# A change to a kernel

A Trainium2 kernel in raw Bass. Each change is traced through the code before it is run; then its result is given, and at the end why.

## The inputs

From the reference program:

~~~python
kernel_name = 'mk_conv_preact_d4_conv_nchw16_e4bbe3'
~~~

The reference program's inputs, by name, type and shape:

~~~text
x: float32 [16, 16, 256, 256]
L0_conv_weight: float32 [16, 16, 3, 3]
L1_conv_W1: float32 [4, 1, 3, 3]
L1_conv_b1: float32 [4]
L1_conv_Wred: float32 [1, 4, 1, 1]
L1_conv_bred: float32 [1]
L1_conv_Wspan: float32 [9, 1, 1, 1]
L1_conv_bspan: float32 [9]
L1_conv_W2: float32 [16, 64, 3, 3]
L1_conv_b2: float32 [16]
L1_conv_Weca: float32 [3]
L2_conv_w: float32 [16]
L2_conv_b: float32 [1]
~~~

## The kernel

This version passes the check below. Parts that the changes do not touch are left out, as marked.

~~~python
from contextlib import ExitStack
import concourse.bass as bass
from concourse import mybir
IMAGES, CHANNELS, SIDE = 16, 16, 256
FEATURES = 4
BLOCK = 8
BLOCKS = SIDE // BLOCK
HALF = BLOCKS // 2
GROUP = 8
PAD = SIDE + 2
PIXELS = SIDE * SIDE
PAIRS = BLOCKS // 2
P = 128
GROUPS = 4
ROW_N = CHANNELS * PAD
EULER = 2.718281828459045
XSLOTS = 2
WINDOW = 6
WINDOWS = 21
STEPS = (WINDOWS + 1) // 2
PARTS = 3
Y_SLOTS = 4
X_SEMS = 8
# ... lines 24 to 31 stand in the diff
def window_pairs(s):
    if s == 0:
        return [(slot, slot) for slot in range(4)]
    if s == WINDOWS - 1:
        return [(slot, 3 * s + 1 + slot) for slot in range(4)]
    return [(slot, 3 * s + slot) for slot in range(1, 4)]
# ... lines 38 to 52 stand in the diff
    ALU = mybir.AluOpType
    ACT = mybir.ActivationFunctionType
    AX = mybir.AxisListType
    ctx = ExitStack()
    with ctx:
        def sb(name, shape):
            return ctx.enter_context(nc.sbuf_tensor(name, shape, f32))
        def sem(name):
            return ctx.enter_context(nc.semaphore(name))
        xt = sb("xt", [P, XSLOTS * BLOCKS, PAD])
        rt = sb("rt", [P, 4, 2, GROUPS * PAD])
        near_t = sb("near_t", [P, RING_T, PAD])
        near_b = sb("near_b", [P, RING_B + 2, PAD])
        ft = [sb(f"ft{k}", [P, GROUPS, 2, PAD]) for k in range(2)]
        fb = [sb(f"fb{k}", [P, GROUPS, 2, SIDE]) for k in range(2)]
        ti = sb("ti", [P, GROUPS, 2, SIDE])
        qt = sb("qt", [P, GROUPS, 2, SIDE])
        n_stage = near_t[:, :, :].rearrange("p (a b) w -> p a b w", a=N_SLOTS)
        yt = sb("yt", [P, Y_SLOTS, 512])
        junk = [yt[:, k // 2, SIDE * (k % 2):SIDE * (k % 2 + 1)] for k in range(2 * Y_SLOTS)]
# ... lines 73 to 79 left out
        w2 = sb("w2", [P, 2, TAPS, 32])
        wl = sb("wl", [P, P])
        wls = sb("wls", [P, P])
        avg = sb("avg", [P, 4, P])
        ident = sb("ident", [P, P])
        bcol = sb("bcol", [P, 6])
# ... lines 86 to 88 left out
        mvh, gsh, tvh = sb("mvh", [P, 2]), sb("gsh", [P, 4]), sb("tvh", [P, 4])
        mvt, gst, tvt = sb("mvt", [P, 2]), sb("gst", [P, 4]), sb("tvt", [P, 4])
# ... lines 91 to 116 left out
        psum = ctx.enter_context(nc.psum_tensor("psum", [P, 8, 512], f32))
        small_h, small_t, small_l, small_y = psum[:, 1, :], psum[:, 0, :], psum[:, 5, :], psum[:, 3, 256:]
# ... lines 119 to 136 left out
        c_summed, c_used = sem("c_summed"), sem("c_used")
        pool_ready, logit_ready, glog_ready, gexp_ready = sem("pool_ready"), sem("logit_ready"), sem("glog_ready"), sem("gexp_ready")
        wl_ready, bias2_ready = sem("wl_ready"), sem("bias2_ready")
        z_summed, z_used = sem("z_summed"), sem("z_used")
        ext_ready, ext_turned, ext_wide, lim_ready = sem("ext_ready"), sem("ext_turned"), sem("ext_wide"), sem("lim_ready")
        coef2_ready, y_summed, y_used, y_added = sem("coef2_ready"), sem("y_summed"), sem("y_used"), sem("y_added")
        gate_ready, x2_made, leaky_made = sem("gate_ready"), sem("x2_made"), sem("leaky_made")
# ... lines 144 to 148 left out
        def need(eng, on, value):
            if value > 0:
                eng.wait_ge(on, value)
# ... lines 152 to 159 left out
        LANDED = [[landed(bottom, t) for t in range(IMAGES * STEPS)] for bottom in (False, True)]
        def loaded(t):
            return 16 * R_DMAS * sum(len(windows(v % STEPS)) for v in range(t % 2, t + 1, 2))
        def landed_n(img, j):
            dmas = [sum(len(n_parts(k, p)) for p in range(4)) for k in N_ORDER]
            place = range(j % N_SLOTS, N_PARTS, N_SLOTS)
            return 16 * (img * sum(dmas[m] for m in place) + sum(dmas[m] for m in place if m <= j))
# ... lines 167 to 171 left out
        def out_parts():
            parts = []
            for g in range(4):
                for p in range(4):
                    for r in range(2):
                        at, row = 32 * p + 16 * r, 64 * g + 16 * p + r + 1
                        if (g, p, r) == (3, 3, 1):
                            parts += [(at, 8 * g, 7, row), (at, 8 * g + 7, 1, 0)]
                        else:
                            parts += [(at, 8 * g, 8, row)]
            return parts
        OUT_PARTS = out_parts()
        def blocks(img, b, n):
            at = (img % XSLOTS) * BLOCKS + b
            return xt[:, at:at + n, 1:SIDE + 1]
# ... lines 187 to 190 left out
        def phases(features, middle, late):
            middle(None, 0)
            for i in range(IMAGES):
                features(before(i), i, following(i))
# ... lines 195 to 201 stand in the diff
            loads = [(w0[:, :, :], consts["w0"]), (same[:, :, :], consts["same"]), (w1[:, :, :], consts["w1"]), (wq[:, :], consts["wq"]),
                     (wab[:, :, :, :, :], consts["wab"]), (w2[:, :, :, :], consts["w2"]),
                     (wl[:, :], consts["wl"]), (avg[:, :, :], consts["avg"]), (ident[:, :], consts["ident"]),
                     (bcol[:, :], consts["bcol"])]
            for dst, src in loads:
                sp.dma_start(dst, src).then_inc(consts_in, 16)
            def load_x(n, k):
                need(sp, x_loaded[k % X_SEMS], (n * (PAIRS // X_SEMS) + k // X_SEMS) * 32)
                for b in (2 * k, 2 * k + 1):
                    src = x[n:n + 1, :, b * BLOCK:(b + 1) * BLOCK, :]
                    sp.dma_start(xt[:, (n % XSLOTS) * BLOCKS + b, 1:SIDE + 1],
                                 bass.AP(src.tensor, src.offset, [[SIDE, BLOCK], [PIXELS, CHANNELS], [1, SIDE]])
                                 ).then_inc(x_loaded[k % X_SEMS], 16)
            def near_top(i, d):
                t = i * STEPS + d
                sp.wait_ge(ti_made, t + 1)
                for s in windows(d):
                    for slot, pair in window_pairs(s):
                        need(sp, c_summed, i * UNITS + ((pair - RING_T) // 4 + 1 if pair >= RING_T else 0))
                        sp.dma_start(near_t[:, pair % RING_T, 1:SIDE + 1], ti[slot::4, :, s % 2, :]).then_inc(nt_loaded[t % 2], 16)
            def store_out(t, rows):
                for half in range(2):
                    sp.wait_ge(out_made[half], (t + 1) * HALF)
                for k in rows:
                    lane, b, n, row = OUT_PARTS[k]
                    at = (t % XSLOTS) * BLOCKS + b
                    dst = out[t:t + 1, :, row:, :]
                    sp.dma_start(bass.AP(dst.tensor, dst.offset, [[PIXELS, CHANNELS], [2 * SIDE, n], [1, SIDE]]),
                                 xt[lane:lane + CHANNELS, at:at + n, 1:SIDE + 1]).then_inc(out_stored, 16)
            def features(t, i, n):
                for d in range(STEPS + 1):
                    if d > 0:
                        near_top(i, d - 1)
                    if t is not None and d in OUT_STEPS:
# ... lines 236 to 260 left out
        def _(pool):
# ... lines 262 to 270 left out
            def load_r(i, d):
                t = i * STEPS + d
                need(pool, f_summed, 4 * (t - 1))
                for half in (1, 0):
                    if d < 2:
                        for j in ((range(3, 6), range(0, 3))[half] if d == 0 else range(6, N_PARTS)):
                            pool.wait_ge(n_stored[j % N_SLOTS], landed_n(i, j))
                    for s in windows(d):
                        for g in range(GROUPS):
                            src = n_scr[half * (SIDE // 2) + WINDOW * s:half * (SIDE // 2) + WINDOW * s + 10, g * GROUPS * PAD:]
                            pool.dma_start(rt[32 * g:32 * g + 30, 2 * (t % 2) + s % 2, half, 0:GROUPS * PAD - 2],
                                           bass.AP(src.tensor, src.offset, [[ROW_N, 10], [1, 3], [1, GROUPS * PAD - 2]])
                                           ).then_inc(r_loaded[half][t % 2], 16)
            def near_bottom(i, d):
                t = i * STEPS + d
                pool.wait_ge(fb_made, 2 * t + 2)
                for s in windows(d):
                    for slot, pair in window_pairs(s):
                        need(pool, c_summed, i * UNITS + ((pair - RING_B) // 4 + 1 if pair >= RING_B else 0))
                        kept = {0: [RING_B], 1: [1, RING_B + 1]}.get(pair, [pair % RING_B])
                        for at in kept:
                            pool.dma_start(near_b[:, at, 1:SIDE + 1], fb[t % 2][slot::4, :, s % 2, :]).then_inc(nb_loaded[t % 2], 16)
            def add_up(t, k):
                if k == 0:
                    nc.gpsimd.memset(acc[:, :], 0.0).then_inc(acc_added, 1)
                pool.wait_ge(acc_added, t * (PAIRS + 1) + k + 1)
                pool.wait_ge(y_added, t * PAIRS + k + 1)
                nc.gpsimd.tensor_tensor(acc[:, :].rearrange("p (b w) -> p b w", w=SIDE), acc[:, :].rearrange("p (b w) -> p b w", w=SIDE),
# ... lines 299 to 313 stand in the diff
                if t is not None:
                    pool.wait_ge(glog_ready, t + 1)
                    nc.gpsimd.tensor_tensor(gexp[:, :], euler[:, :], glog[:, :], ALU.pow).then_inc(gexp_ready, 1)
                    rstd(t, 2, tvt)
                if n is not None:
                    rstd(n, 1, tvh)
            def late(t):
                for k in range(PAIRS):
# ... lines 322 to 326 left out
        def _(pe):
            pe.wait_ge(consts_in, 160)
            pe.wait_ge(const_made, MADE)
            def group_stats(img, k, small, mv, mats):
                pe.wait_ge(stat_ready[k], img + 1)
                for m, mat in enumerate(mats):
                    last = nc.tensor.matmul(small[:, 2 * m:2 * m + 2], avg[:, mat, :], mv[:, :], start=True, stop=True)
                last.then_inc(group_ready[k], 1)
            def conv1_ready(i, d, half, turn):
                t = i * STEPS + d
                if turn == 0:
                    pe.wait_ge(r_loaded[half][t % 2], loaded(t))
                need(pe, ft_made, 2 * t + (turn if half == 0 else 0))
                need(pe, fb_made, 2 * t + (2 if half == 0 else turn))
            def conv1(i, d, half, turn, a, g):
                t = i * STEPS + d
                n = len(windows(d))
                kind = 0 if half == 0 else n == 1 and 2 or 1
                row = 32 * (2 * turn + a)
                done = nc.tensor.matmul(psum[32 * g:32 * g + 32, a, 0:SIDE * n], w1[row:row + 30, kind, :],
                                        rt[row:row + 30, 2 * (t % 2):2 * (t % 2) + n, half, g * PAD:g * PAD + SIDE], start=True, stop=True)
                if (a, g) == (1, GROUPS - 1):
                    done.then_inc(f_summed, 1)
# ... lines 350 to 359 left out
            def spans_ready(i, d, part):
                t = i * STEPS + d
# ... lines 362 to 366 left out
            def span(i, d, part, dx, g, c):
                t = i * STEPS + d
                n = len(windows(d))
                done = nc.tensor.matmul(psum[32 * c:32 * c + 32, 4 + g, 0:SIDE * n], wab[32 * g:32 * g + 32, int(n == 1), part, dx, :],
                                        ft[t % 2][32 * g:32 * g + 32, c, 0:n, dx:dx + SIDE], start=(dx == 0), stop=(dx == 2))
                if (dx, g, c) == (2, 1, GROUPS - 1):
                    done.then_inc(ab_summed, 1)
            def spans_conv1(i, d, part):
                half = 1 - part
                if d > 0:
                    spans_ready(i, d - 1, part)
                for turn in range(4):
                    first_turn, last_turn = turn == 0 and d < STEPS, turn == 3 and d < STEPS
                    if first_turn:
                        conv1_ready(i, d, half, 0)
                    if last_turn:
                        conv1_ready(i, d, half, 1)
                    for c in range(GROUPS):
                        for a in range(2):
                            if first_turn:
                                conv1(i, d, half, 0, a, c)
                            if turn > 0 and d > 0:
                                span(i, d - 1, part, turn - 1, a, c)
                            if turn < 3 and d > 0:
                                span(i, d - 1, part, turn, 2 + a, c)
# ... lines 392 to 405 stand in the diff
                    e, dx = tap // 3, tap % 3
                    rows = 32 * s
                    at = (2 * v + e + kind) % slots
                    if kind == 1 and v == 31:
                        step = RING_B + e - at
                        last = nc.tensor.matmul(bank[rows:rows + 32, :], w2[:, kind, tap, :], ring[:, at:at + step + 1:step, dx:dx + SIDE],
                                                start=(k == 0), stop=(k == TAPS - 1))
                    elif at + 1 < slots:
                        last = nc.tensor.matmul(bank[rows:rows + 32, :], w2[:, kind, tap, :], ring[:, at:at + 2, dx:dx + SIDE],
                                                start=(k == 0), stop=(k == TAPS - 1))
                    else:
                        for j, slot in enumerate((at, 0)):
                            last = nc.tensor.matmul(bank[rows:rows + 32, SIDE * j:SIDE * (j + 1)], w2[:, kind, tap, :],
                                                    ring[:, slot, dx:dx + SIDE], start=False, stop=(k == TAPS - 1 and j == 1))
                if u == UNITS - 1 and k == TAPS - 2:
                    for d in range(3):
                        nc.tensor.matmul(bank[32:64, SIDE:2 * SIDE], w2[:, 1, 3 + d, :], near_b[:, RING_B, d:d + SIDE], start=False, stop=False)
                        nc.tensor.matmul(bank[96:128, SIDE:2 * SIDE], w2[:, 0, d, :], near_t[:, 0, d:d + SIDE], start=False, stop=False)
                if k == TAPS - 1:
                    last.then_inc(c_summed, 1)
            def head_groups(n):
                group_stats(n, 0, small_h, mvh, (0,))
            def head_bias(n):
                pe.wait_ge(w0_ready, n + 1)
                for c in range(4):
                    for k in range(6):
                        last = nc.tensor.matmul(small_h[32 * c:32 * c + 32, 8:9], w0s[0:32, k, :], gsh[0:32, 0:1], start=(k == 0), stop=(k == 5))
                last.then_inc(bias0_ready, 1)
            def tail_logit(t):
                pe.wait_ge(ti_made, (t + 1) * STEPS)
                pe.wait_ge(pool_ready, t + 1)
                nc.tensor.matmul(small_t[:, 0:1], avg[:, 3, :], pooled[:, 0:1], start=True, stop=True).then_inc(logit_ready, 1)
            def tail_bias(t):
                pe.wait_ge(wl_ready, (t + 1) * 2)
                nc.tensor.matmul(small_l[:, 4:5], wl[:, :], ab[:, 1:2], start=True, stop=True).then_inc(bias2_ready, 1)
            def second(t, i, d, part):
# ... lines 442 to 457 stand in the diff
                pe.wait_ge(means_read, t + 1)
                pe.wait_ge(acc_added, (t + 1) * (PAIRS + 1))
                nc.tensor.matmul(psum[:, 3, 0:SIDE], avg[:, 2, :], acc[:, 0:SIDE], start=True, stop=False)
# ... lines 461 to 469 stand in the diff
                    spans_conv1(i, d, 1)
                    if n is not None and d == STEPS:
                        head_bias(n)
                    second(t, i, d, 1)
# ... lines 474 to 487 stand in the diff
                    pe.wait_ge(w0_ready, n + 1)
                    pe.wait_ge(x_wrapped, (n + 1) * 2)
                if g == 3 and part == 1:
                    pe.wait_ge(first_kept, n + 1)
                if part == 0:
                    need(pe, l0_used, (n * 4 + g) * 2)
                else:
                    pe.wait_ge(l0_begun, n * 4 + g + 1)
                for dx in range(3):
                    for p in range(4):
                        for c in range(4):
                            at = (n % XSLOTS) * BLOCKS + GROUP * g + 2 * p + (part and c == 3)
                            row = 32 * ((c + part) % 4)
                            weight = w0s[row:row + 32, 3 * part + dx, :]
                            dst = psum[32 * p:32 * p + 32, 4 + c, :]
                            begin, end = part == 0 and dx == 0, part == 1 and dx == 2
                            if part and (g, p, c) == (3, 3, 3):
                                nc.tensor.matmul(dst[:, 0:SIDE], weight, xt[row:row + 32, at, dx:dx + SIDE], start=begin, stop=False)
                                last = nc.tensor.matmul(dst[:, SIDE:2 * SIDE], weight, first[:, dx:dx + SIDE], start=begin, stop=end)
                            else:
                                last = nc.tensor.matmul(dst, weight, xt[row:row + 32, at:at + 2, dx:dx + SIDE], start=begin, stop=end)
# ... lines 509 to 546 stand in the diff
                pe.wait_ge(y_used, (t + 1) * PAIRS)
                groups_y(t)
                swap(t)
# ... lines 550 to 553 left out
        def _(act):
# ... lines 555 to 557 left out
            def top(i, d, turn):
                t = i * STEPS + d
                n = len(windows(d))
                act.wait_ge(f_summed, 4 * t + turn + 3)
                if turn == 0:
                    need(act, ab_summed, 2 * (t - 1))
                nc.scalar.activation(ft[t % 2][:, 2 * turn:2 * turn + 2, 0:n, 1:SIDE + 1],
                                     psum[:, 0:2, 0:SIDE * n].rearrange("p a (s w) -> p a s w", w=SIDE),
                                     ACT.Mish, bias=bcol[:, 3:4]).then_inc(ft_made, 1)
            def bottom(i, d, turn):
                t = i * STEPS + d
# ... lines 569 to 573 left out
                nc.scalar.activation(fb[t % 2][:, 2 * turn:2 * turn + 2, 0:n, :], psum[:, 0:2, 0:SIDE * n].rearrange("p a (s w) -> p a s w", w=SIDE),
                                     ACT.Mish, bias=bcol[:, 5 if n == 1 else 4:6 if n == 1 else 5]).then_inc(fb_made, 1)
            def reduced(i, d):
                t = i * STEPS + d
                n = len(windows(d))
                act.wait_ge(q_summed, t + 1)
                need(act, ab_mult, t)
                nc.scalar.activation(qt[:, :, 0:n, :], psum[:, 4:8, 0:SIDE * n].rearrange("p g (s w) -> p g s w", w=SIDE),
# ... lines 582 to 588 stand in the diff
                    if k == TAPS - 1:
                        output(i, u)
            def l0_evicted(n, g):
# ... lines 592 to 595 left out
                at = (n % XSLOTS) * BLOCKS + GROUP * g
                for c in (0, 2):
                    dst = xt[:, at:at + GROUP, 1:SIDE + 1].rearrange("p (j c) w -> p c j w", c=4)
                    nc.scalar.activation(dst[:, c:c + 2, :, :], psum[:, 4 + c:6 + c, :].rearrange("p c (j w) -> p c j w", w=SIDE),
                                         ACT.Identity, bias=nb0[:, :]).then_inc(l0_used, 1)
            def wrap(n):
                for u in range(X_SEMS):
                    act.wait_ge(x_loaded[u], (n + 1) * (PAIRS // X_SEMS) * 32)
                at = (n % XSLOTS) * BLOCKS
                b = slice(at, at + BLOCKS)
# ... lines 606 to 608 left out
                need(act, l0_summed, n * 4)
                nc.scalar.activation(first[:, :], xt[0:32, at, :], ACT.Copy).then_inc(first_kept, 1)
            def y_evicted(t, k):
                if k == 0:
# ... lines 613 to 619 stand in the diff
                for b in range(HALF, BLOCKS):
                    nc.scalar.activation(blocks(t, b, 1), blocks(t, b, 1), ACT.Identity,
                                         scale=osc[:, b:b + 1], bias=obi[:, b:b + 1]).then_inc(out_made[1], 1)
            def second(t, i, d, part):
# ... lines 624 to 630 stand in the diff
                for d in range(STEPS + 1):
                    if d < STEPS:
                        bottom(i, d, 0)
                        bottom(i, d, 1)
                    second(t, i, d, 0)
                    if d < STEPS:
# ... lines 637 to 639 left out
                    if d < STEPS:
                        reduced(i, d)
                    second(t, i, d, 2)
                    if n is not None and d == STEPS - 1:
                        wrap(n)
            def middle(t, n):
                for g in range(4):
# ... lines 647 to 657 stand in the diff
                    act.wait_ge(n_coef, n + 1)
                    for j, k in enumerate(N_ORDER):
                        if j >= N_SLOTS:
                            act.wait_ge(n_stored[j % N_SLOTS], landed_n(n, j - N_SLOTS))
                        nc.scalar.activation(n_stage[:, j % N_SLOTS, :, 1:SIDE + 1], blocks(n, 4 * k, 4),
                                             ACT.Identity, scale=sv_new[:, 2:3], bias=sv_new[:, 3:4]).then_inc(n_made, 1)
            def late(t):
                for k in range(PAIRS):
# ... lines 666 to 670 left out
        def _(dve):
# ... lines 672 to 686 left out
            def aggregate(side, img, done, bn, dst):
                dve.wait_ge(done, (img + 1) * PAIRS)
                link(side, V.bn_aggr(dst, bn[:, :, :].rearrange("p a b -> p (a b)")))
            def group_rstd(side, img, k, sets):
                small, gs, tv = ((small_h, gsh, tvh), (small_t, gst, tvt))[side]
# ... lines 692 to 713 left out
            def x_moments(n, k):
                dve.wait_ge(x_loaded[k % X_SEMS], (n * (PAIRS // X_SEMS) + k // X_SEMS + 1) * 32)
                V.bn_stats(bnx[:, k, :], blocks(n, 2 * k, 2)).then_inc(x_stats, 1)
# ... lines 717 to 728 left out
            def tail_pool(t):
                link(TAIL, V.tensor_copy(sv[:, :], sv_new[:, :]))
                dve.wait_ge(c_used, (t + 1) * UNITS)
                V.reduce_sum(pooled[:, 0:1], msum[:, :], AX.X).then_inc(pool_ready, 1)
            def tail_gate(t):
                dve.wait_ge(logit_ready, t + 1)
                V.tensor_scalar(glog[:, :], small_t[:, 0:1], -1.0 / PIXELS, None, ALU.mult).then_inc(glog_ready, 1)
# ... lines 736 to 745 left out
            def tail_weights(t):
                group_rstd(TAIL, t, 2, 1)
                V.tensor_scalar(ab[:, 1:2], gst[:, 0:1], -1.0, rs[2][:, 0:1], ALU.mult, ALU.mult).then_inc(wl_ready, 1)
                V.tensor_scalar(wls[:, :], wl[:, :], rs[2][:, 0:1], None, ALU.mult).then_inc(wl_ready, 1)
            def tail_bias(t):
                dve.wait_ge(bias2_ready, t + 1)
                link(TAIL, V.tensor_scalar(nb2[:, :], small_l[:, 4:5], bcol[:, 1:2], None, ALU.add))
            def z_extremes(t, k):
                dve.wait_ge(z_summed, t * PAIRS + k + 1)
                V.tensor_reduce(mnmx[:, 0, k:k + 1], psum[:, 2 + k % 2, :], AX.X, ALU.max).then_inc(z_used, 1)
                V.tensor_reduce(mnmx[:, 1, k:k + 1], psum[:, 2 + k % 2, :], AX.X, ALU.min).then_inc(z_used, 1)
            def limits(t):
                dve.wait_ge(z_used, (t + 1) * PAIRS * 2)
                V.tensor_reduce(lim[:, 0:1], mnmx[:, 0, :], AX.X, ALU.max)
                link(TAIL, V.tensor_reduce(lim[:, 1:2], mnmx[:, 1, :], AX.X, ALU.min))
                V.tensor_scalar(ext[:, 0:1], lim[:, 0:1], nb2[:, :], None, ALU.add)
                V.tensor_scalar(ext[:, 1:2], lim[:, 1:2], nb2[:, :], -1.0, ALU.add, ALU.mult).then_inc(ext_ready, 1)
                dve.wait_ge(ext_turned, t + 1)
                link(TAIL, V.tensor_reduce(ext_c[:, :], small_l[0:2, 8:8 + P].rearrange("p (r c) -> p c r", c=CHANNELS), AX.X, ALU.max))
                for r in range(BLOCK):
                    last = V.tensor_copy(ext_r[:, CHANNELS * r:CHANNELS * (r + 1)], ext_c[:, :])
                last.then_inc(ext_wide, 1)
                dve.wait_ge(lim_ready, t + 1)
                V.tensor_copy(lim[:, 0:1], small_l[:, 0:1])
                link(TAIL, V.tensor_scalar(lim[:, 1:2], small_l[:, 1:2], -1.0, None, ALU.mult))
                link(TAIL, V.scalar_tensor_tensor(out=lim[:, 2:4], in0=lim[:, 0:2], scalar=0.1, in1=lim[:, 0:2],
                                                  op0=ALU.mult, op1=ALU.max))
                link(TAIL, V.tensor_scalar(inv[:, :], lim[:, 2:3], lim[:, 3:4], 1e-8, ALU.subtract, ALU.add))
                link(TAIL, V.reciprocal(inv[:, :], inv[:, :]))
                V.tensor_scalar(binv[:, :], nb2[:, :], inv[:, :], None, ALU.mult)
                V.tensor_scalar(cst[:, :], lim[:, 3:4], inv[:, :], -1.0, ALU.mult, ALU.mult).then_inc(coef2_ready, 1)
            def y_added_up(t, k):
                if k == 0:
                    dve.wait_ge(coef2_ready, t + 1)
                if k < PAIRS:
                    dve.wait_ge(y_used, t * PAIRS + k + 1)
                    y = yt[:, k % Y_SLOTS, :]
                    V.scalar_tensor_tensor(out=y, in0=y, scalar=0.1, in1=y, op0=ALU.mult, op1=ALU.max).then_inc(leaky_made, 1)
                if k > 0:
                    dve.wait_ge(y_added, t * PAIRS + k)
                    V.bn_stats(bn3[:, k - 1, :], blocks(t, 2 * (k - 1), 2)).then_inc(x3_stats, 1)
                if k < PAIRS:
                    dve.wait_ge(leaky_made, t * PAIRS + k + 1)
                    V.scalar_tensor_tensor(out=blocks(t, 2 * k, 2), in0=y.rearrange("p (b w) -> p b w", w=SIDE), scalar=cst[:, :],
                                           in1=blocks(t, 2 * k, 2), op0=ALU.add, op1=ALU.add).then_inc(y_added, 1)
            def y_moments(t):
                aggregate(TAIL, t, x3_stats, bn3, mvt[:, :])
                V.scalar_tensor_tensor(out=mvt[:, 1:2], in0=mvt[:, 0:1], scalar=mvt[:, 0:1], in1=mvt[:, 1:2],
# ... lines 794 to 803 left out
            def y_sums(t):
                dve.wait_ge(rstd_ready[3], t + 1)
                link(TAIL, V.tensor_scalar(gm3[:, 2:3], gm3[:, 0:1], rs[3][:, 0:1], None, ALU.mult))
# ... lines 807 to 814 stand in the diff
                    if at % 8 == 7:
                        link(TAIL, last)
            def y_gates(t):
# ... lines 818 to 821 left out
            def out_half(t):
                for b in range(HALF):
                    V.tensor_scalar(blocks(t, b, 1), blocks(t, b, 1), osc[:, b:b + 1], obi[:, b:b + 1],
                                    ALU.mult, ALU.add).then_inc(out_made[0], 1)
            def features(t, i, n):
                for d in range(STEPS + 1):
                    if d > 0:
                        inverted(i, d - 1, 0)
                    if n is not None and d == STEPS:
                        head_weights(n)
# ... lines 832 to 853 stand in the diff
                        for k in X_STEPS.get(d - 1, ()):
                            x_moments(n, k)
                        if d == STEPS - 1:
                            head_moments(n)
                if n is not None:
                    head_bias(n)
            def l0_moments(n, g):
                for k in range(4 * g, 4 * g + 4):
                    dve.wait_ge(l0_used, (n * 4 + g + 1) * 2)
# ... lines 863 to 890 stand in the diff
                for k in range(PAIRS + 1):
                    y_added_up(t, k)
# ... lines 893 to 900 stand in the diff
                x_moments(0, k)
            head_moments(0)
            head_weights(0)
            head_bias(0)
            phases(features, middle, late)
def _weights(L0, W1, b1, Wred, bred, Wspan, bspan, W2, b2, Weca, w, b):
# ... lines 907 to 913 left out
    w2 = np.zeros((P, 2, TAPS, 32), np.float32)
    bcol = np.zeros((P, 6), np.float32)
    bcol[:, 0] = bred[0]
    bcol[:, 1] = b[0]
    for r in range(BLOCK):
        bcol[16 * r:16 * r + 16, 2] = b2
    for row in range(0, P, 32):
        for part in range(2):
            for r_in in range(2):
                for r_out in range(2):
# ... lines 924 to 926 left out
                    for dx in range(3):
                        at, to = row + 16 * r_in, 16 * r_out
                        w0[at:at + 16, 3 * part + dx, to:to + 16] = L0[:, :, 2 - dy, 2 - dx].T
                        if dy == 1 and dx == 1:
                            same[at:at + 16, 3 * part + dx, to:to + 16] = np.eye(CHANNELS)
# ... lines 932 to 934 left out
    for g in range(GROUPS):
        at = 32 * g
# ... lines 937 to 1009 left out
~~~

## The check

Each version is built for the chip and then run in the instruction-level simulator with its race detector on. The run must end, and the outputs must be finite and agree with the reference within bounds. A version can fail by a data race, a semaphore race, a deadlock, NaN or inf, wrong values, a read of memory that it has not written, or a refusal by the build. The simulator fills memory that was never written with NaN and refuses most reads of bytes that still belong to an earlier tile.

## Change 1, to the kernel above

~~~diff
--- before.py
+++ after.py
@@ -24,8 +24,10 @@
 N_SLOTS = 4
 N_PARTS = 8
 N_ORDER = (3, 4, 5, 7, 0, 1, 2, 6)
-OUT_STEPS = {4: range(0, 11), 5: range(11, 22), 6: range(22, 33)}
-X_STEPS = {7: range(0, 6), 8: range(6, 11), 9: range(11, 16)}
+OUT_STEPS = {6: range(0, 17), 7: range(17, 33)}
+X_STEPS = {8: range(0, 8), 9: range(8, 16)}
+ADD_STEPS = {0: range(0, 3), 1: range(3, 8), 2: range(8, 13), 3: range(13, 16)}
+Y_STEPS = {0: (0, 0, 2, 4), 1: (4, 6, 8, 10), 2: (10, 12, 14, 16)}
 RING_T, RING_B = 16, 18
 UNITS = 16
 TAPS = 6
@@ -38,15 +40,23 @@
 def last_window(u):
     return min((4 * u + 4) // 3, WINDOWS - 1)
 def pass_table():
+    upto = {(2, 2): 3, (3, 0): 5, (3, 1): 7, (3, 2): 9, (STEPS, 0): 76, (STEPS, 1): 80}
+    for d in range(4, STEPS):
+        for part in range(PARTS):
+            upto[d, part] = 9 * (d - 3) + 3 * (part + 1)
     table, done = {}, 0
     for d in range(STEPS + 1):
-        ready = TAPS * sum(last_window(u) // 2 + 2 <= d for u in range(UNITS))
         for part in range(PARTS):
-            upto = done + -(-(ready - done) // (PARTS - part)) if part or ready - done > TAPS else done
-            table[d, part] = [(k // TAPS, k % TAPS) for k in range(done, upto)]
-            done = upto
+            end = upto.get((d, part), done)
+            assert end <= TAPS * sum(last_window(u) // 2 + 2 + (part == 0) <= d for u in range(UNITS))
+            table[d, part] = [(k // TAPS, k % TAPS) for k in range(done, end)]
+            done = end
     rest = [(k // TAPS, k % TAPS) for k in range(done, UNITS * TAPS)]
     return table, rest
+def unit_bank(u):
+    return 2 if u < 2 else 3 - u % 2
+def y_bank(k):
+    return 2 + k % 2 if k < 10 else 3
 PASSES, REST = pass_table()
 def build(nc, x, consts, n_scr, out):
     f32 = mybir.dt.float32
@@ -195,7 +205,7 @@
                 middle(i, following(i))
             late(IMAGES - 1)
         def y_pairs(d, part):
-            return range(8 * d + (0, 2, 5)[part], 8 * d + (2, 5, 8)[part]) if d < 2 else ()
+            return range(Y_STEPS[d][part], Y_STEPS[d][part + 1]) if d in Y_STEPS else ()
         block = ctx.enter_context(nc.Block())
         @block.sync
         def _(sp):
@@ -299,15 +309,16 @@
                                         blocks(t, 2 * k, 2), ALU.add).then_inc(acc_added, 1)
             def features(t, i, n):
                 load_r(i, 0)
-                for d in range(STEPS):
+                for d in range(STEPS + 1):
                     if d + 1 < STEPS:
                         load_r(i, d + 1)
-                    if t is not None and d < 3:
-                        for k in (range(0, 6), range(6, 13), range(13, 16))[d]:
+                    if d > 0:
+                        near_bottom(i, d - 1)
+                    if t is not None and d in ADD_STEPS:
+                        for k in ADD_STEPS[d]:
                             add_up(t, k)
-                        if d == 2:
+                        if d == 3:
                             rstd(t, 3, tvt)
-                    near_bottom(i, d)
                 if n is not None:
                     rstd(n, 0, tvh)
             def middle(t, n):
@@ -392,14 +403,14 @@
                             if last_turn:
                                 conv1(i, d, half, 1, a, c)
             def conv2(i, u, k):
-                bank = psum[:, 2 + u % 2, :]
+                bank = psum[:, unit_bank(u), :]
                 if k == 0:
                     t = i * STEPS + last_window(u) // 2
                     for v in (t - 1, t):
                         if v >= 0:
                             pe.wait_ge(nt_loaded[v % 2], LANDED[0][v])
                             pe.wait_ge(nb_loaded[v % 2], LANDED[1][v])
-                    need(pe, c_used, i * UNITS + u - 1)
+                    need(pe, c_used, i * UNITS + (1 if u == 1 else u - 1))
                 for s in range(4):
                     ring, slots, kind, v = ((near_t, RING_T, 0, 2 * u + s) if s < 2 else (near_b, RING_B, 1, 2 * u + s - 2))
                     tap = (k + 3 * kind) % TAPS
@@ -442,16 +453,16 @@
                 if t is not None:
                     for k in y_pairs(d, part):
                         layer2(t, k, 1)
-                    if d == 2 and part == 0:
-                        pe.wait_ge(y_used, (t + 1) * PAIRS)
-                    if d == 2 and part == 1:
-                        groups_y(t)
-                    if d == 2 and part == 2:
-                        swap(t)
-                    if d == 3 and part == 0:
+                    if (d, part) == (4, 1):
                         pe.wait_ge(vs_made, t + 1)
                 for u, k in PASSES[d, part]:
                     conv2(i, u, k)
+                if t is not None:
+                    if (d, part) == (3, 0):
+                        pe.wait_ge(y_used, (t + 1) * PAIRS)
+                        groups_y(t)
+                    if (d, part) == (3, 2):
+                        swap(t)
             def groups_y(t):
                 group_stats(t, 3, small_y, mvt, (0, 1))
             def swap(t):
@@ -461,9 +472,10 @@
                 nc.tensor.matmul(psum[:, 3, 0:SIDE], avg[:, 2, :], acc[:, SIDE:2 * SIDE], start=False, stop=True).then_inc(swap_summed, 1)
             def features(t, i, n):
                 for d in range(STEPS + 1):
-                    spans_conv1(i, d, 0)
                     if t is not None and d == 0:
-                        limits(t)
+                        limits_conv1(t, i)
+                    else:
+                        spans_conv1(i, d, 0)
                     if n is not None and d == STEPS:
                         head_groups(n)
                     second(t, i, d, 0)
@@ -474,14 +486,24 @@
                     if d < STEPS:
                         reduce(i, d)
                     second(t, i, d, 2)
-            def limits(t):
-                layer2(t, PAIRS - 2, 0)
-                layer2(t, PAIRS - 1, 0)
+            def extremes_turned(t):
                 pe.wait_ge(ext_ready, t + 1)
                 nc.tensor.transpose(small_l[0:2, 8:8 + P], ext[:, :], ident[:, :]).then_inc(ext_turned, 1)
+            def limits(t):
                 pe.wait_ge(ext_wide, t + 1)
                 nc.tensor.matmul(small_l[:, 0:2], ext_r[:, :], ident[0:2, 0:2], start=True, stop=True).then_inc(lim_ready, 1)
                 pe.wait_ge(coef2_ready, t + 1)
+            def limits_conv1(t, i):
+                conv1_ready(i, 0, 1, 0)
+                for c in range(GROUPS):
+                    for a in range(2):
+                        conv1(i, 0, 1, 0, a, c)
+                extremes_turned(t)
+                conv1_ready(i, 0, 1, 1)
+                for c in range(GROUPS):
+                    for a in range(2):
+                        conv1(i, 0, 1, 1, a, c)
+                limits(t)
             def layer0(n, g, part):
                 if g == 0 and part == 0:
                     need(pe, ti_made, n * STEPS)
@@ -509,38 +531,40 @@
                 last.then_inc((l0_begun, l0_summed)[part], 1)
             def layer2(t, k, again):
                 if not again:
+                    if k == 0:
+                        pe.wait_ge(wl_ready, (t + 1) * 2)
                     pe.wait_ge(x2_made, t * PAIRS + k + 1)
                     need(pe, z_used, (t * PAIRS + k - 1) * 2)
                 else:
-                    need(pe, y_used, t * PAIRS + k - 1)
-                nc.tensor.matmul(psum[:, 2 + k % 2, :], wls[:, :], blocks(t, 2 * k, 2),
+                    need(pe, y_used, t * PAIRS + (k - 1 if k < 10 else k))
+                nc.tensor.matmul(psum[:, y_bank(k) if again else 2 + k % 2, :], wls[:, :], blocks(t, 2 * k, 2),
                                  start=True, stop=True).then_inc((z_summed, y_summed)[again], 1)
             def middle(t, n):
                 for g in range(4):
-                    if n is not None:
-                        layer0(n, g, 0)
-                    if t is not None and g == 3:
-                        group_stats(t, 2, small_t, mvt, (0,))
-                    if n is not None:
-                        layer0(n, g, 1)
-                    if t is not None:
-                        if g < 2:
-                            for u, k in REST[g * len(REST) // 2:(g + 1) * len(REST) // 2]:
-                                conv2(t, u, k)
-                        if g == 2:
-                            tail_logit(t)
+                    for part in range(2):
+                        if n is not None:
+                            layer0(n, g, part)
+                        if t is not None:
+                            if (g, part) == (0, 1):
+                                for u, k in REST:
+                                    conv2(t, u, k)
+                            if (g, part) == (1, 0):
+                                tail_logit(t)
+                            if (g, part) == (2, 0):
+                                group_stats(t, 2, small_t, mvt, (0,))
+                            if g == 3:
+                                layer2(t, 2 * part, 0)
+                                layer2(t, 2 * part + 1, 0)
+                if n is not None:
+                    group_stats(n, 1, small_h, mvh, (0,))
                 if t is not None:
                     if n is not None:
                         pe.wait_ge(l0_used, (n + 1) * 8)
                     tail_bias(t)
-                    layer2(t, 0, 0)
-                    layer2(t, 1, 0)
-                if n is not None:
-                    group_stats(n, 1, small_h, mvh, (0,))
-                if t is not None:
-                    for k in range(2, PAIRS - 2):
+                    for k in range(4, PAIRS):
                         layer2(t, k, 0)
             def late(t):
+                extremes_turned(t)
                 limits(t)
                 for k in range(PAIRS):
                     layer2(t, k, 1)
@@ -582,7 +606,7 @@
                                      ACT.Relu, bias=bcol[:, 0:1]).then_inc(q_made, 1)
             def output(i, u):
                 act.wait_ge(c_summed, i * UNITS + u + 1)
-                nc.scalar.activation(psum[:, 2 + u % 2, :], psum[:, 2 + u % 2, :], ACT.Mish, bias=bcol[:, 2:3],
+                nc.scalar.activation(psum[:, unit_bank(u), :], psum[:, unit_bank(u), :], ACT.Mish, bias=bcol[:, 2:3],
                                      accum_out=msum[:, u:u + 1]).then_inc(c_used, 1)
             def outputs(i, passes):
                 for u, k in passes:
@@ -613,7 +637,7 @@
                     act.wait_ge(coef2_ready, t + 1)
                 act.wait_ge(y_summed, t * PAIRS + k + 1)
                 need(act, y_added, t * PAIRS + k + 1 - Y_SLOTS)
-                nc.scalar.activation(yt[:, k % Y_SLOTS, :], psum[:, 2 + k % 2, :],
+                nc.scalar.activation(yt[:, k % Y_SLOTS, :], psum[:, y_bank(k), :],
                                      ACT.Identity, scale=inv[:, :], bias=binv[:, :]).then_inc(y_used, 1)
             def out_half(t):
                 act.wait_ge(coef3_ready, t + 1)
@@ -624,7 +648,7 @@
                 if t is not None:
                     for k in y_pairs(d, part):
                         y_evicted(t, k)
-                    if d == 4 and part == 0:
+                    if d == 6 and part == 0:
                         out_half(t)
                 outputs(i, PASSES[d, part])
             def features(t, i, n):
@@ -647,11 +671,11 @@
                     if n is not None:
                         l0_evicted(n, g)
                     if t is not None:
-                        if g < 2:
-                            outputs(t, REST[g * len(REST) // 2:(g + 1) * len(REST) // 2])
-                        if g == 2:
+                        if g == 0:
+                            outputs(t, REST)
+                        if g == 1:
                             act.wait_ge(gate_ready, t + 1)
-                        for k in ((), (), range(0, 6), range(6, PAIRS))[g]:
+                        for k in ((), range(0, 4), range(4, 9), range(9, PAIRS))[g]:
                             nc.scalar.activation(blocks(t, 2 * k, 2), blocks(t, 2 * k, 2),
                                                  ACT.Identity, scale=ad[:, 0:1], bias=ad[:, 1:2]).then_inc(x2_made, 1)
                 if n is not None:
@@ -807,8 +831,8 @@
                 dve.wait_ge(swap_summed, t + 1)
                 V.tensor_scalar(vs[:, :], psum[:, 3, 0:SIDE], gm3[:, 1:2], None, ALU.add).then_inc(vs_made, 1)
                 dve.wait_ge(vs_made, t + 1)
-            def y_dots(t, half):
-                for at in range(HALF * half, HALF * half + HALF):
+            def y_dots(t, begin, end):
+                for at in range(begin, end):
                     last = V.scalar_tensor_tensor(out=junk[at % 8].rearrange("p (b w) -> p b w", b=1), in0=blocks(t, at, 1), scalar=gm3[:, 0:1],
                                                   in1=vs[:, :].rearrange("p (b w) -> p b w", b=1), op0=ALU.add, op1=ALU.mult,
                                                   accum_out=dots[:, at:at + 1])
@@ -832,22 +856,24 @@
                     if t is not None:
                         for k in y_pairs(d, 0):
                             y_added_up(t, k)
-                        if d == 2:
+                        if d == 3:
                             y_added_up(t, PAIRS)
                             y_moments(t)
                             y_groups(t)
-                        if d == 3:
-                            y_dots(t, 0)
+                        if d == 4:
+                            y_sums(t)
+                            y_dots(t, 0, 8)
+                        if d == 5:
+                            y_dots(t, 24, 32)
                     if d > 0:
                         inverted(i, d - 1, 1)
                     if t is not None:
                         for part in range(1, PARTS):
                             for k in y_pairs(d, part):
                                 y_added_up(t, k)
-                        if d == 2:
-                            y_sums(t)
-                        if d == 3:
-                            y_dots(t, 1)
+                        if d == 4:
+                            y_dots(t, 8, 24)
+                        if d == 5:
                             y_gates(t)
                             out_half(t)
                     if n is not None:
@@ -863,28 +889,27 @@
                     V.bn_stats(bn1[:, k, :], blocks(n, 2 * k, 2)).then_inc(x1_stats, 1)
             def middle(t, n):
                 for g in range(4):
+                    if t is not None and g == 3:
+                        for k in range(4):
+                            z_extremes(t, k)
                     if n is not None:
                         l0_moments(n, g)
                     if t is not None:
-                        if g == 1:
+                        if g == 0:
                             tail_pool(t)
                             tail_gate(t)
-                        if g == 2:
+                        if g == 1:
                             tail_weights(t)
                 if n is not None:
                     aggregate(HEAD, n, x1_stats, bn1, sv_new[:, 0:2])
                     second_moment(1, sv_new, mvh)
-                if t is not None:
-                    tail_bias(t)
-                    z_extremes(t, 0)
-                    z_extremes(t, 1)
-                if n is not None:
                     group_rstd(HEAD, n, 1, 1)
                     V.tensor_copy(sv_new[:, 2:3], rs[1][:, 0:1])
                     V.scalar_tensor_tensor(out=sv_new[:, 3:4], in0=gsh[:, 0:1], scalar=-1.0, in1=rs[1][:, 0:1],
                                            op0=ALU.mult, op1=ALU.mult).then_inc(n_coef, 1)
                 if t is not None:
-                    for k in range(2, PAIRS):
+                    tail_bias(t)
+                    for k in range(4, PAIRS):
                         z_extremes(t, k)
                     limits(t)
             def late(t):
@@ -893,8 +918,7 @@
                 y_moments(t)
                 y_groups(t)
                 y_sums(t)
-                y_dots(t, 0)
-                y_dots(t, 1)
+                y_dots(t, 0, BLOCKS)
                 y_gates(t)
                 out_half(t)
             for k in range(PAIRS):
~~~

### Trace

1. The hunks, in diff order.
- Constants and `pass_table`: `OUT_STEPS`, `X_STEPS`, new `ADD_STEPS` and `Y_STEPS`, an explicit `upto` with an assert, and new `unit_bank`, `y_bank` (PSUM banks 2 and 3).
- `y_pairs`: reads `Y_STEPS`.
- Pool `features`: `near_bottom` shifted to `d - 1`, `add_up` spread over d 0..3, `rstd(t, 3)` at d 3.
- PE `conv2`: bank and `c_used` wait. PE `second`: `vs_made` wait at (4,1), `groups_y` at (3,0), `swap` at (3,2).
- PE `limits`: split by `extremes_turned`, interleaved in `limits_conv1`. `layer2`: new `wl_ready` wait, y bank and `y_used` wait. `middle`: REST all in g 0, z pairs 0..3 in g 3.
- ACT: banks, `out_half` at d 6, REST and x2 earlier.
- DVE: `y_sums`, `y_dots` and `y_gates` at d 4 and 5; middle reordered; `late` uses one `y_dots(t, 0, BLOCKS)`.

2. Does the assert hold at build? `last_window(u)//2` for u = 0..15 is 0,1,2,2,3,4,4,5,6,6,7,8,8,9,10,10. (2,2): 3 of 6. (3,0): 5 of 6. (3,1) and (3,2): 7 and 9 of 12. For d 4..10, part 0: 12/12, 21/24, 30/30, 39/42, 48/48, 57/60, 66/66. Parts 1 and 2: 18/24 at d 4, 27/30 at d 5, 72/78 at d 10. STEPS is 11: (11,0) 76/78 and (11,1) 80/84. REST is taps 80..95, starting inside unit 13 at k 2. The assert closes.

3. Banks of y against conv2. y pairs 0..9 alternate banks 2 and 3; 10..15 all sit in bank 3. `need(pe, y_used, t * PAIRS + (k - 1 if k < 10 else k))`: k = 2 waits for pair 0 evicted; k = 10 waits for 10, so pairs 8 and 9 are out; k = 15 waits for 15. Unit 0 starts at (2,2) in bank 2, after PE has passed the wait of k = 14, so pair 8 has been read. ACT uses the same `y_bank(k)`.

4. Units: 0 and 1 in bank 2, 2 in bank 3, 3 in bank 2, ..., 14 in bank 3, 15 in bank 2. Unit 1 waits `c_used` 16i+1, which is unit 0 read. Unit 2 waits 16i+1 but follows the swap in bank 3: it starts with tap 12 in (4,1), after `pe.wait_ge(vs_made, t + 1)`, which DVE signals after reading the swap. Unit 3 waits 2 (unit 1 read); unit 4 waits 3 (unit 2 read). Does unit 0 collide with unit 15 of the previous image, given a wait of only 16i-1? In between, PE waits `x2_made`, which follows `gate_ready`, `pool_ready` and `c_used` 16(t+1). That suspicion falls.

5. Bank 3 at d 3: `groups_y` waits `y_used` 16(t+1), then `stat_ready[3]`; `swap` waits `means_read` and all 17 acc increments. Unit 0 and unit 1 are open in bank 2 then, so `start=True` in bank 3 clears none of their bits: the Trainium skill's PSUM page bounds the clear to one bank.

6. Could ring waits deadlock with the later conv2? `near_top(i, 2)` at SP step 3 holds pair 16, so it needs unit 0 done; that falls at PE (3,1), whose units 0 and 1 need only window steps 0 and 1. `near_top(3)` goes to pair 24: 3 units, 18 taps, (4,2); unit 4, its first reader, starts at (5,2). `near_top(5)` to pair 36: 6 units, (6,2); unit 7 starts at (7,2). `near_top(9)` to pair 60: 12 units, 72 taps, (10,2); unit 13 starts at (11,1). Each threshold is reached before PE needs the data, and before the following `inverted` one d later.

7. Pool order. Iteration 3 is `load_r(4)`, `near_bottom(2)` (pair 18, unit 0), `add_up` 13..15, `rstd`. PE reaches (3,1) without these: conv1 of d 3 needs `load_r(3)` from iteration 2, and `groups_y` needs DVE moments, which rest on `y_added`, not on `acc_added`. `swap` at (3,2) then finds the sums coming. Earlier: iteration 0 waits `y_added` 3 (y pairs 0..3 at d 0), iteration 1 waits 8 (4..9 at d 1), iteration 2 waits 13 (10..15 at d 2). The last `near_bottom(10)` runs at d 11, before REST needs step 10. The guard of `fb` in ACT `bottom` is left out; `near_bottom(d-2)` is issued in iteration d-1, so such a wait can be met.

8. `limits_conv1` replaces `spans_conv1(i, 0, 0)`. At d 0 that function issued only conv1 half 1, turns 0 and 1, in the same c, a order; `f_summed` therefore rises as before. Turn 1 needs one `fb_made`, from ACT after turn 0. Are banks 0 and 1 still being read as `small_t` or `small_h`? `r_loaded` follows n_stored, n_made and `n_coef`, which DVE issues after those reads. Bank 5 is safe: `ext_ready` comes first, and `coef2_ready` at the end follows DVE's reads of `small_l` before `reduce`.

9. Middle, with n present. PE (0,1) finishes REST; ACT g 0 outputs it; DVE g 0 `tail_pool` needs all `c_used`. PE (1,0) `tail_logit` needs `pool_ready`, and DVE then takes `logit_ready`. PE (2,0) `group_stats(t, 2)` needs `stat_ready[2]`; the line that increments it is left out, as is the end of the gate work. `tail_weights` in DVE g 1 waits on that PE step, and layer0(n,2,0) only needs ACT evictions 0 and 1. No cycle appears.

10. z pairs: `layer2(0)` at (3,0) now waits `wl_ready` before the first read of `wls`. `layer2(2)` waits `z_used` for pair 0; DVE g 3 takes `z_extremes` 0..3 before `l0_moments(n, 3)`, and ACT made x2 0..3 in g 1. PE then issues `group_stats(n, 1)`, DVE meets it before `tail_bias`; that order matches on both queues. `tail_bias` writes bank 5 after `l0_used` (n+1)*8. Pairs 4..15 follow on both sides, so `limits` sees all 32 increments. With n None the same lines hold.

11. Does the REST move endanger `n_stage`, which aliases `near_t`? ACT writes it after `outputs(t, REST)`, which waits `c_summed` for unit 15.

12. Output tail. `y_dots` covers 0..8, 8..24, 24..32, each ending at `at % 8 == 7`; `y_gates` follows at d 5, and `out_half` after it. `junk` overwrites `yt` only after `y_added_up(t, PAIRS)`. ACT scales at (6,0); SP stores at d 6 and 7 after `near_top(5)` and `near_top(6)`. x moments run at d 9 and 10, before `head_moments` at d 10. The SP lines issuing `load_x` are left out, so their link to `out_stored` cannot be traced.

13. `late`: `extremes_turned`, `limits`, then y pairs with the same bank rule; z pairs 14 and 15 moved into `middle` for PE and DVE alike.

14. No fault was found. The riskiest access is unit 0 accumulating in bank 2 while y pairs still pass; the `y_used` wait at k ≥ 10 closes it, and `vs_made` at (4,1) closes unit 2. Some risk remains in unseen waits around `ti`, `fb` and `load_x`. The forecast is that the version passes.

Verdict before the run: it passes the check (chance of passing: 84 in 100).

### Result

The version passed the check. It also gave the right result on a Trainium2 chip.

## Why change 1 passed

A near version failed with a data race:

~~~text
RaceCondition: Single-core race (core 0)
READ(wls) without proper synchronization with prior op WRITE(wls) which is DVE instruction #117, but this READ is only synchronized with DVE instructions through #108.
Prior Instruction I-60100 : DVE TensorScalarPtr out=[dt.float32@wls_set:[[128, 128], [1, 128]]] in=[dt.float32@wl_set:[[128, 128], [1, 128]], dt.float32@rs2_set:[[2, 128], [1, 1]]] op0=AluOpType.mult reverse0=False op1=AluOpType.bypass reverse1=False apply_transpose=False is_tensor_scalar_addr=False is_scalar_tensor_tensor=False is_tensor_tensor_scan=False negate_second_output=False  update:S[wl_ready]++1
[cut]
~~~

From that version to this one:

~~~diff
--- before.py
+++ after.py
@@ -532,4 +532,6 @@
             def layer2(t, k, again):
                 if not again:
+                    if k == 0:
+                        pe.wait_ge(wl_ready, (t + 1) * 2)
                     pe.wait_ge(x2_made, t * PAIRS + k + 1)
                     need(pe, z_used, (t * PAIRS + k - 1) * 2)
~~~

The weakest place is the early z pairs. `middle` now issues `layer2(t, 2 * part, 0)` and `layer2(t, 2 * part + 1, 0)` at g 3, ahead of `tail_bias(t)`. In the passing kernel `tail_bias(t)`, with `pe.wait_ge(wl_ready, (t + 1) * 2)`, stood before `layer2(t, 0, 0)` on the PE queue, so it covered the read of `wls`.

This version repeats that wait inside `layer2` at `k == 0`. `tail_weights` increments `wl_ready` twice per image, the second time on the write of `wls`, so (t + 1) * 2 means both writes are complete. Pairs 1 to 15 follow the same wait on PE.

The near version lacks just these two lines. Its message names `WRITE(wls)`, DVE #117, carrying `update:S[wl_ready]++1`, and a READ synchronized only through DVE #108; the reader is likely the matmul of pair 0. In its `layer2`, `x2_made` is the remaining wait with effect for pair 0. It reaches back to `gate_ready` through ACT, and no printed ACT wait ahead of it reaches `tail_weights`.

The deciding rule, from the message and the code: another engine's read of what a compute instruction wrote, with no drain or barrier between the two, must be ordered after the write by a wait, directly or through a chain of waits, that counts that write's own increment, or that of a later compute instruction on the writing engine.

The trace in hindsight. Step 10 decided it: `layer2(0)` "now waits `wl_ready` before the first read of `wls`", which is exactly what the near version lacks. Step 14 names unit 0 in bank 2 as riskiest; the near run points at `wls`.

Step 5 is false in "Unit 0 and unit 1 are open in bank 2 then". PE (3,0) ends after 5 of unit 0's 6 taps, so `groups_y` meets only unit 0 open; (3,2) ends 3 taps into unit 1, so `swap` meets only unit 1. Its conclusion about separate banks stands.

Step 13 is false in "moved into `middle` for PE and DVE alike". Only PE moved z pairs 14 and 15, out of `limits`; DVE already took them in `middle`, in the removed `for k in range(2, PAIRS):` over `z_extremes`. Both queues now handle them in `middle`, so nothing else changes.

Steps 7, 9 and 12 left doubts on unprinted lines (the `fb` guard, the `stat_ready[2]` increment, `load_x`). The pass settles them for the simulator's check, and the chip gave the right result.

To carry over. When a matmul is moved ahead of a step on its own queue, list the waits that step performed and check that the moved read still waits, directly or through another engine's waits, on the increment of the write it consumes, or, where the write is compute, on that of a later compute instruction or drain on the same engine, as `layer2` does here for `wls`.
